# A change to a kernel

A Trainium2 kernel in Tile for eight cores. Each change is traced through the code before it is run; then its result is given, and at the end why.

## The inputs

From the reference program:

~~~python
kernel_name = 'mk_audio_tower_d1_tok_audfeat1024_r4_b118d9'
~~~

The reference program's inputs, by name, type and shape, before any split over the cores:

~~~text
x: bfloat16 [64, 80, 125]
L0_tok_W: bfloat16 [640, 256]
L0_tok_b: bfloat16 [256]
L0_tok_gamma: bfloat16 [256]
L0_tok_beta: bfloat16 [256]
L0_attn_w_q: bfloat16 [256, 256]
L0_attn_w_k: bfloat16 [256, 256]
L0_attn_w_v: bfloat16 [256, 256]
L0_attn_w_o: bfloat16 [256, 256]
L0_ffn_gate_w: bfloat16 [8, 256]
L0_ffn_gate_b: bfloat16 [8]
L0_ffn_w1: bfloat16 [8, 256, 1024]
L0_ffn_b1: bfloat16 [8, 1024]
L0_ffn_w2: bfloat16 [8, 1024, 256]
L0_ffn_b2: bfloat16 [8, 256]
~~~

## The kernel

This version passes the check below.

~~~python
import numpy as np
import concourse.bass as bass
from concourse import mybir
F32 = mybir.dt.float32
BF16 = mybir.dt.bfloat16
FP16 = mybir.dt.float16
ALU = mybir.AluOpType
ACT = mybir.ActivationFunctionType
AX = mybir.AxisListType
P = 128
D = 256
NE = 8
H = 1024
NB = 4
S = 30
EPS = 1e-5
RMAGIC = 1536.0
def input_shard_spec():
    return {"x": (("core_a", "core_b", "hbm"), None, None)}
def _consts():
    c = np.zeros((P, 128 + 128 + 8), np.float32)
    for p in range(P):
        for q in range(P):
            if p // 32 == q // 32 and p % 32 < S:
                c[p, q] = 1.0 / S
    c[:, 128:256] = np.eye(P)
    for p in range(P):
        c[p, 256] = 1.0 if (p // 16) % 2 == 0 else 0.0
        c[p, 257] = 1.0 if (p // 16) % 2 == 1 else 0.0
        c[p, 258 + p // 32] = 1.0 if p % 32 < S else 0.0
    return c
def kernel(tc, ins, outs):
    nc = tc.nc
    out = outs[0]
    V, A, G, T, SP = nc.vector, nc.scalar, nc.gpsimd, nc.tensor, nc.sync
    ctab = nc.inline_tensor(_consts(), "ctab")
    with (
        tc.sbuf_pool(name="cst", bufs=1) as cst,
        tc.sbuf_pool(name="wk", bufs=2) as wk,
        tc.sbuf_pool(name="sm", bufs=2) as sm,
        tc.sbuf_pool(name="hp", bufs=3) as hp,
        tc.psum_pool(name="ps", bufs=4) as ps,
    ):
        A.preload_act_table_set("natural_log_exp_and_others")
        xs = []
        for c in range(2):
            xt = cst.tile([80, NB + 1, 128], BF16, name=f"x{c}")
            V.memset(xt[:, 0:NB, 125:128], 0.0)
            V.memset(xt[:, NB, 0:8], 0.0)
            SP.dma_start(
                xt[:, 0:NB, 0:125],
                ins["x"][c * NB:(c + 1) * NB].rearrange("b m t -> m b t"),
            )
            xs.append(xt)
        wt = cst.tile([80, 8, D], BF16, name="wt")
        A.dma_start(wt[:], ins["L0_tok_W"].rearrange("(m f) d -> m f d", f=8))
        brow = cst.tile([1, D], BF16, name="brow")
        A.dma_start(brow[:], ins["L0_tok_b"][None, :])
        ct = cst.tile([P, 264], F32, name="ct")
        A.dma_start(ct[:], ctab[:, :])
        gam = cst.tile([P, D], BF16, name="gam")
        bet = cst.tile([P, D], BF16, name="bet")
        G.dma_start(gam[:], ins["L0_tok_gamma"][None, :].broadcast_to([P, D]))
        G.dma_start(bet[:], ins["L0_tok_beta"][None, :].broadcast_to([P, D]))
        wall = cst.tile([P, 4, 2, D], BF16, name="wall")
        for i, n in enumerate("qkvo"):
            SP.dma_start(wall[:, i], ins[f"L0_attn_w_{n}"].rearrange("(o p) i -> p o i", p=P))
        gw = cst.tile([NE, D], BF16, name="gw")
        G.dma_start(gw[:], ins["L0_ffn_gate_w"][:, :])
        gb = cst.tile([1, NE], BF16, name="gb")
        G.dma_start(gb[:], ins["L0_ffn_gate_b"][None, :])
        b1r = cst.tile([64, P], BF16, name="b1r")
        G.dma_start(b1r[:], ins["L0_ffn_b1"].rearrange("e (m p) -> (e m) p", p=P))
        b2r = cst.tile([NE, D], BF16, name="b2r")
        G.dma_start(b2r[:], ins["L0_ffn_b2"][:, :])
        w1s, w2s = [], []
        for e in range(NE):
            w1t = cst.tile([P, 2, H], BF16, name=f"w1_{e}")
            SP.dma_start(w1t[:], ins["L0_ffn_w1"][e].rearrange("(k p) h -> p k h", p=P))
            w2t = cst.tile([P, 8, D], BF16, name=f"w2_{e}")
            SP.dma_start(w2t[:], ins["L0_ffn_w2"][e].rearrange("(m p) o -> p m o", p=P))
            w1s.append(w1t)
            w2s.append(w2t)
        ones = cst.tile([1, P], BF16, name="ones")
        V.memset(ones[:], 1.0)
        onesf = cst.tile([P, P], F32, name="onesf")
        V.memset(onesf[:], 1.0)
        epst = cst.tile([P, 1], F32, name="epst")
        V.memset(epst[:], EPS)
        blk = ct[:, 0:128]
        idf = ct[:, 128:256]
        idb = cst.tile([P, P], BF16, name="idb")
        V.tensor_copy(idb[:], idf)
        asum = cst.tile([P, 4], F32, name="asum")
        for i in range(4):
            if i < 2:
                V.tensor_reduce(asum[:, i:i + 1], wall[:, i], AX.XY, ALU.add, apply_absolute_value=True)
            else:
                junk = wk.tile([P, 2, D], BF16, name="junk")
                A.activation(junk[:], wall[:, i], ACT.Abs, accum_out=asum[:, i:i + 1])
        psm = ps.tile([P, 4], F32, tag="mm", name="psm")
        T.matmul(psm[:], onesf[:], asum[:], start=True, stop=True)
        wm = cst.tile([P, 4], F32, name="wm")
        V.tensor_scalar(wm[:], psm[:], 1.0 / (D * D), 1e-5, ALU.mult, ALU.max)
        thr = cst.tile([P, 4], F32, name="thr")
        V.tensor_scalar(thr[:], wm[:], 0.5, None, ALU.mult)
        nthr = cst.tile([P, 4], F32, name="nthr")
        V.tensor_scalar(nthr[:], wm[:], -0.5, None, ALU.mult)
        qks = cst.tile([P, 1], F32, name="qks")
        V.tensor_scalar(qks[:], wm[:, 0:1], wm[:, 1:2], 0.25, ALU.mult, ALU.mult)
        wT = []
        for i in range(4):
            neg = wk.tile([P, 2 * D], BF16, name="neg")
            V.tensor_scalar(neg[:], wall[:, i].rearrange("p a b -> p (a b)"), nthr[:, i:i + 1], None, ALU.is_lt)
            ter = wk.tile([P, 2, D], BF16, name="ter")
            V.scalar_tensor_tensor(ter[:].rearrange("p a b -> p (a b)"), wall[:, i].rearrange("p a b -> p (a b)"),
                                   thr[:, i:i + 1], neg[:], ALU.is_gt, ALU.subtract)
            pt = ps.tile([P, 2, D], BF16, tag="mm", name="pt")
            for k in range(2):
                for o in range(2):
                    T.transpose(pt[:, k, o * P:(o + 1) * P], ter[:, o, k * P:(k + 1) * P], idb[:])
            wtt = cst.tile([P, 2, D], BF16, name=f"wT{i}")
            A.copy(wtt[:], pt[:])
            wT.append(wtt)
        gwT = cst.tile([P, 2, NE], BF16, name="gwT")
        pg = ps.tile([P, 2, NE], BF16, tag="mm", name="pg")
        for k in range(2):
            T.transpose(pg[:, k], gw[:, k * P:(k + 1) * P], idb[:NE, :NE])
        A.copy(gwT[:], pg[:])
        b1T = cst.tile([P, 64], F32, name="b1T")
        pb = ps.tile([P, 64], BF16, tag="mm", name="pb")
        T.transpose(pb[:], b1r[:], idb[:64, :64])
        A.copy(b1T[:], pb[:])
        def rsq(dst, src, scale=-0.5):
            ln = sm.tile([P, 1], F32, name="ln")
            A.activation(ln[:], src, ACT.Ln, bias=epst[:])
            A.activation(dst, ln[:], ACT.Exp, scale=scale)
        def quantize(cen, rb, cmax, c):
            am = sm.tile([P, 1], F32, name="am")
            V.tensor_scalar(am[:], cmax, rb, 1e-5, ALU.mult, ALU.max)
            rc = sm.tile([P, 1], F32, name="rc")
            V.reciprocal(rc[:], am[:])
            qs = sm.tile([P, 1], F32, name="qs")
            V.tensor_scalar(qs[:], rc[:], rb, 127.0, ALU.mult, ALU.mult)
            dq = sm.tile([P, 1], F32, name="dq")
            V.tensor_scalar(dq[:], am[:], 1.0 / 127.0, None, ALU.mult)
            qi = wk.tile([P, D], FP16, name="qi")
            V.tensor_scalar(qi[:], cen, qs[:], RMAGIC, ALU.mult, ALU.add)
            y = wk.tile([P, D], BF16, name="y")
            V.tensor_scalar(y[:], qi[:], RMAGIC, dq[:], ALU.subtract, ALU.mult)
            return y
        hs, KT2, QT, vms = [], [], [], []
        for c in range(2):
            p0 = ps.tile([P, D], F32, tag="mm", name="p0")
            T.matmul(p0[:], ones[:], brow[:], start=True, stop=False)
            for f in range(8):
                lh = xs[c][:].rearrange("m b t -> m (b t)")[:, f:f + 512:4]
                T.matmul(p0[:], lh, wt[:, f], start=False, stop=(f == 7))
            st = sm.tile([P, 6], F32, name="st")
            V.bn_stats(st[:], p0[:])
            mv = sm.tile([P, 2], F32, name="mv")
            V.bn_aggr(mv[:], st[:])
            r0 = sm.tile([P, 1], F32, name="r0")
            rsq(r0[:], mv[:, 1:2])
            t0 = wk.tile([P, D], F32, name="t0")
            V.scalar_tensor_tensor(t0[:], p0[:], mv[:, 0:1], gam[:], ALU.subtract, ALU.mult)
            h = cst.tile([P, D], F32, name=f"h{c}")
            V.scalar_tensor_tensor(h[:], t0[:], r0[:], bet[:], ALU.mult, ALU.add)
            hs.append(h)
            st2 = sm.tile([P, 6], F32, name="st2")
            V.bn_stats(st2[:], h[:])
            mv2 = sm.tile([P, 2], F32, name="mv2")
            V.bn_aggr(mv2[:], st2[:])
            r2 = sm.tile([P, 1], F32, name="r2")
            rsq(r2[:], mv2[:, 1:2])
            cen = wk.tile([P, D], F32, name="cen")
            V.tensor_scalar(cen[:], h[:], mv2[:, 0:1], None, ALU.subtract)
            cmax = sm.tile([P, 1], F32, name="cmax")
            V.tensor_reduce(cmax[:], cen[:], AX.X, ALU.max, apply_absolute_value=True)
            rat = sm.tile([P, 1], F32, name="rat")
            V.tensor_scalar(rat[:], mv2[:, 1:2], r2[:], r2[:], ALU.mult, ALU.mult)
            pv = ps.tile([P, 1], F32, tag="mm", name="pv")
            T.matmul(pv[:], blk, rat[:], start=True, stop=True)
            rb = sm.tile([P, 1], F32, name="rb")
            rsq(rb[:], pv[:])
            s1 = sm.tile([P, 1], F32, name="s1")
            V.tensor_scalar(s1[:], rb[:], r2[:], None, ALU.mult)
            y = quantize(cen[:], s1[:], cmax[:], c)
            pt = ps.tile([P, 2, P], BF16, tag="mm", name="pt2")
            for k in range(2):
                T.transpose(pt[:, k], y[:, k * P:(k + 1) * P], idb[:])
            yT = wk.tile([P, 2, P], BF16, name="yT")
            A.copy(yT[:], pt[:])
            pk = ps.tile([P, 2, P], F32, tag="mm", name="pk")
            pq = ps.tile([P, 2, P], F32, tag="mm", name="pq")
            for pp, w in ((pk, 1), (pq, 0)):
                for j in range(2):
                    for k in range(2):
                        T.matmul(pp[:, j], wT[w][:, k, j * P:(j + 1) * P], yT[:, k], start=(k == 0), stop=(k == 1))
            kt = wk.tile([P, 2, 2, P], BF16, name="kt")
            V.tensor_scalar(kt[:, 0], pk[:], ct[:, 256:257], None, ALU.mult)
            A.activation(kt[:, 1], pk[:], ACT.Copy, scale=ct[:, 257:258])
            qt = wk.tile([P, 2, P], BF16, name="qt")
            A.copy(qt[:], pq[:])
            KT2.append(kt)
            QT.append(qt)
            pvv = ps.tile([P, D], F32, tag="mm", name="pvv")
            for k in range(2):
                T.matmul(pvv[:], yT[:, k], wT[2][:, k], start=(k == 0), stop=(k == 1))
            vm = wk.tile([P, NB, 16, 17], BF16, name="vm")
            vb = wk.tile([P, 16, 17], BF16, name="vb")
            G.memset(vb[:, :, 16:17], 1.0)
            A.copy(vb[:, :, 0:16], pvv[:].rearrange("p (h d) -> p h d", h=16))
            for b in range(NB):
                G.tensor_scalar(vm[:, b], vb[:], ct[:, 258 + b:259 + b], None, ALU.mult)
            vms.append(vm)
        xnT = cst.tile([P, 2, 2, P], BF16, name="xnT")
        accs, gates = [], []
        with tc.psum_pool(name="psc", bufs=1) as psc:
            sc_ps = []
            for c in range(2):
                sc = psc.tile([P, 4, 512], F32, name="sc")
                for g in range(4):
                    for b in range(NB):
                        for j in range(2):
                            T.matmul(
                                sc[32 * b:32 * b + 32, g, j * 64:j * 64 + 60].rearrange("p (i k) -> p i k", i=2),
                                QT[c][32 * g:32 * g + 32, j, 32 * b:32 * b + 32],
                                KT2[c][32 * g:32 * g + 32, :, j, 32 * b:32 * b + S],
                                start=True, stop=True, tile_position=(32 * g, 32 * b),
                            )
                sv = sc[:, :, 0:128].rearrange("p g (j x) -> p g j x", j=2)[:, :, :, 0:60].rearrange(
                    "p g j (i k) -> p g j i k", i=2)
                mx = wk.tile([P, 4, 2, 2], F32, name="mx")
                sub = wk.tile([P, 4, 2, 2, 32], BF16, name="sub")
                if c == 0 or c == 1:
                    G.memset(sub[:], 0.0)
                for j in range(2):
                    V.tensor_reduce(mx[:, :, j], sv[:, :, j], AX.X, ALU.max)
                    V.tensor_tensor(sub[:, :, j, :, 0:S], sv[:, :, j],
                                    mx[:, :, j].unsqueeze(3).broadcast_to([P, 4, 2, S]), ALU.subtract)
                pe = wk.tile([P, 16, 32], BF16, name="pe")
                A.activation(pe[:], sub[:].rearrange("p g j i k -> p (g j i) k"), ACT.Exp, scale=qks[:])
                pT = wk.tile([P, 16, 32], BF16, name="pT")
                V.transpose(pT[:].rearrange("p h k -> p (h k)"), pe[:].rearrange("p h k -> p (h k)"))
                po = ps.tile([P, 16, 17], F32, tag="mm", name="po")
                for g in range(4):
                    for j in range(2):
                        for i in range(2):
                            hh = j * 8 + g * 2 + i
                            sl = g * 4 + j * 2 + i
                            for b in range(NB):
                                T.matmul(po[32 * b:32 * b + 32, hh], pT[:, sl], vms[c][:, b, hh],
                                         start=True, stop=True, tile_position=(0, 32 * b))
                ri = sm.tile([P, 16], F32, name="ri")
                V.reciprocal(ri[:], po[:, :, 16])
                rim = sm.tile([P, 16], F32, name="rim")
                V.tensor_scalar(rim[:], ri[:], wm[:, 2:3], None, ALU.mult)
                o = wk.tile([P, D], F32, name="o")
                V.tensor_tensor(o[:].rearrange("p (h d) -> p h d", h=16), po[:, :, 0:16],
                                rim[:].unsqueeze(2).broadcast_to([P, 16, 16]), ALU.mult)
                st = sm.tile([P, 6], F32, name="sto")
                V.bn_stats(st[:], o[:])
                mv = sm.tile([P, 2], F32, name="mvo")
                V.bn_aggr(mv[:], st[:])
                me = sm.tile([P, 2], F32, name="me")
                V.tensor_copy(me[:, 0:1], mv[:, 0:1])
                V.tensor_scalar(me[:, 1:2], mv[:, 0:1], mv[:, 0:1], mv[:, 1:2], ALU.mult, ALU.add)
                pv = ps.tile([P, 2], F32, tag="mm", name="pvo")
                T.matmul(pv[:], blk, me[:], start=True, stop=True)
                mb = sm.tile([P, 2], F32, name="mb")
                V.tensor_copy(mb[:], pv[:])
                vb_ = sm.tile([P, 1], F32, name="vb_")
                nm2 = sm.tile([P, 1], F32, name="nm2")
                V.tensor_scalar(nm2[:], mb[:, 0:1], mb[:, 0:1], None, ALU.mult)
                V.tensor_scalar(vb_[:], mb[:, 1:2], nm2[:], 0.0, ALU.subtract, ALU.max)
                rb = sm.tile([P, 1], F32, name="rbo")
                rsq(rb[:], vb_[:])
                cen = wk.tile([P, D], F32, name="ceno")
                V.tensor_scalar(cen[:], o[:], mb[:, 0:1], None, ALU.subtract)
                cmax = sm.tile([P, 1], F32, name="cmaxo")
                V.tensor_reduce(cmax[:], cen[:], AX.X, ALU.max, apply_absolute_value=True)
                y = quantize(cen[:], rb[:], cmax[:], c)
                pt = ps.tile([P, 2, P], BF16, tag="mm", name="pt3")
                for k in range(2):
                    T.transpose(pt[:, k], y[:, k * P:(k + 1) * P], idb[:])
                yT = wk.tile([P, 2, P], BF16, name="yTo")
                A.copy(yT[:], pt[:])
                pw = ps.tile([P, D], F32, tag="mm", name="pw")
                for k in range(2):
                    T.matmul(pw[:], yT[:, k], wT[3][:, k], start=(k == 0), stop=(k == 1))
                h2 = cst.tile([P, D], F32, name=f"hh{c}")
                V.scalar_tensor_tensor(h2[:], pw[:], wm[:, 3:4], hs[c][:], ALU.mult, ALU.add)
                st = sm.tile([P, 6], F32, name="st3")
                V.bn_stats(st[:], h2[:])
                mv = sm.tile([P, 2], F32, name="mv3")
                V.bn_aggr(mv[:], st[:])
                r3 = sm.tile([P, 1], F32, name="r3")
                rsq(r3[:], mv[:, 1:2])
                xn = wk.tile([P, D], BF16, name="xn")
                V.tensor_scalar(xn[:], h2[:], mv[:, 0:1], r3[:], ALU.subtract, ALU.mult)
                pt = ps.tile([P, 2, P], BF16, tag="mm", name="pt4")
                for k in range(2):
                    T.transpose(pt[:, k], xn[:, k * P:(k + 1) * P], idb[:])
                A.copy(xnT[:, :, c], pt[:])
                pl = ps.tile([P, NE], F32, tag="mm", name="pl")
                T.matmul(pl[:], ones[:], gb[:], start=True, stop=False)
                for k in range(2):
                    T.matmul(pl[:], xnT[:, k, c], gwT[:, k], start=False, stop=(k == 1))
                m8 = sm.tile([P, 8], F32, name="m8")
                V.max(m8[:], pl[:])
                nm = sm.tile([P, 1], F32, name="nm")
                V.tensor_scalar(nm[:], m8[:, 0:1], -1.0, None, ALU.mult)
                ex = sm.tile([P, NE], F32, name="ex")
                es = sm.tile([P, 1], F32, name="es")
                A.activation(ex[:], pl[:], ACT.Exp, bias=nm[:], accum_out=es[:])
                er = sm.tile([P, 1], F32, name="er")
                V.reciprocal(er[:], es[:])
                mk = sm.tile([P, NE], F32, name="mk")
                V.tensor_scalar(mk[:], pl[:], m8[:, 1:2], er[:], ALU.is_ge, ALU.mult)
                gt = cst.tile([P, NE], F32, name=f"gt{c}")
                V.tensor_tensor(gt[:], mk[:], ex[:], ALU.mult)
                gates.append(gt)
                pgt = ps.tile([NE, P], F32, tag="mm", name="pgt")
                T.transpose(pgt[:], gt[:], idf)
                gT = wk.tile([NE, P], BF16, name="gT")
                A.copy(gT[:], pgt[:])
                pb2 = ps.tile([P, D], F32, tag="mm", name="pb2")
                T.matmul(pb2[:], gT[:], b2r[:], start=True, stop=True)
                ac = cst.tile([P, D], F32, name=f"acc{c}")
                V.tensor_tensor(ac[:], pb2[:], h2[:], ALU.add)
                accs.append(ac)
        mine = cst.tile([P, 2, D], BF16, name="mine")
        hbufs = []
        for i in range(3):
            hb = cst.tile([P, 8, 8, 32], BF16, name=f"hb{i}")
            G.memset(hb[:].rearrange("p a b c -> p (a b) c")[:, :, S:32], 0.0)
            hbufs.append(hb)
        xv = xnT[:].rearrange("p k c (b t) -> p k (c b) t", t=32)[:, :, :, 0:S]
        with tc.psum_pool(name="psh", bufs=4, reuse_waits="tile") as psh:
            for e in range(NE):
                hb = hbufs[e % 3]
                for m2 in range(4):
                    ph = psh.tile([P, 2, 240], F32, name="ph")
                    for mm in range(2):
                        m = m2 * 2 + mm
                        for k in range(2):
                            T.matmul(ph[:, mm].rearrange("p (b t) -> p b t", t=S),
                                     w1s[e][:, k, m * P:(m + 1) * P], xv[:, k], start=(k == 0), stop=(k == 1))
                    for mm in range(2):
                        m = m2 * 2 + mm
                        dst = hb[:, m, :, 0:S]
                        src = ph[:, mm].rearrange("p (b t) -> p b t", t=S)
                        bia = b1T[:, e * 8 + m:e * 8 + m + 1]
                        if mm == 0:
                            A.activation(dst, src, ACT.Relu, bias=bia)
                        else:
                            V.tensor_scalar(dst, src, bia, 0.0, ALU.add, ALU.max)
                for c in range(2):
                    py = ps.tile([P, D], F32, tag="mm", name="py")
                    for m in range(8):
                        T.matmul(py[:], hb[:, m, 4 * c:4 * c + 4].rearrange("p b t -> p (b t)"),
                                 w2s[e][:, m], start=(m == 0), stop=(m == 7))
                    dst = accs[c][:] if e < NE - 1 else mine[:, c]
                    V.scalar_tensor_tensor(dst, py[:], gates[c][:, e:e + 1], accs[c][:], ALU.mult, ALU.add)
        every = cst.tile([P, 8, 2 * D], BF16, name="every")
        with tc.collective(replica_groups=[list(range(8))], shared_outs=[every[:]], sems=1) as cc:
            (recv,) = cc.sems
            inc = cc.remote_dma_broadcast_einops(every[:], mine[:].rearrange("p c d -> p (c d)"),
                                                 remote_sem=recv, repeat="R p f -> S p R f")
            cc.wait_inc(recv, inc, acquire=[every[:]])
        ov = out.rearrange("(r c b) q d -> b q r c d", r=8, c=2)
        for b in range(NB):
            eng = SP if b % 2 == 0 else A
            eng.dma_start(ov[b], every[32 * b:32 * b + S].rearrange("q r (c d) -> q r c d", c=2))
~~~

## The check

Each version is built for the chip and then run in the instruction-level simulator with its race detector on. The run must end, and the outputs must be finite and agree with the reference within bounds. A version can fail by a data race, a semaphore race, a deadlock, NaN or inf, wrong values, a read of memory that it has not written, or a refusal by the build. The simulator fills memory that was never written with NaN and refuses most reads of bytes that still belong to an earlier tile. Tile gives a tile its slot at its first write; tiles of one tag take their slots in the order in which the code first writes them, while other ready work may be reordered; a deadlock over slots is found when the kernel is built.

## Change 1, to the kernel above

~~~diff
--- before.py
+++ after.py
@@ -15,14 +15,16 @@
 S = 30
 EPS = 1e-5
 RMAGIC = 1536.0
+NCT = 392
 def input_shard_spec():
     return {"x": (("core_a", "core_b", "hbm"), None, None)}
 def _consts():
-    c = np.zeros((P, 128 + 128 + 8), np.float32)
+    c = np.zeros((P, NCT), np.float32)
     for p in range(P):
         for q in range(P):
             if p // 32 == q // 32 and p % 32 < S:
                 c[p, q] = 1.0 / S
+                c[p, 264 + q] = 1.0
     c[:, 128:256] = np.eye(P)
     for p in range(P):
         c[p, 256] = 1.0 if (p // 16) % 2 == 0 else 0.0
@@ -37,299 +39,320 @@
     with (
         tc.sbuf_pool(name="cst", bufs=1) as cst,
         tc.sbuf_pool(name="wk", bufs=2) as wk,
-        tc.sbuf_pool(name="sm", bufs=2) as sm,
+        tc.sbuf_pool(name="sm", bufs=10) as sm,
         tc.sbuf_pool(name="hp", bufs=3) as hp,
-        tc.psum_pool(name="ps", bufs=4) as ps,
+        tc.psum_pool(name="ps", bufs=1) as ps,
     ):
         A.preload_act_table_set("natural_log_exp_and_others")
-        xs = []
+        xs = [cst.tile([80, NB + 1, 128], BF16, name=f"x{c}") for c in range(2)]
         for c in range(2):
-            xt = cst.tile([80, NB + 1, 128], BF16, name=f"x{c}")
-            V.memset(xt[:, 0:NB, 125:128], 0.0)
-            V.memset(xt[:, NB, 0:8], 0.0)
-            SP.dma_start(
-                xt[:, 0:NB, 0:125],
-                ins["x"][c * NB:(c + 1) * NB].rearrange("b m t -> m b t"),
-            )
-            xs.append(xt)
-        wt = cst.tile([80, 8, D], BF16, name="wt")
-        A.dma_start(wt[:], ins["L0_tok_W"].rearrange("(m f) d -> m f d", f=8))
-        brow = cst.tile([1, D], BF16, name="brow")
-        A.dma_start(brow[:], ins["L0_tok_b"][None, :])
-        ct = cst.tile([P, 264], F32, name="ct")
-        A.dma_start(ct[:], ctab[:, :])
-        gam = cst.tile([P, D], BF16, name="gam")
-        bet = cst.tile([P, D], BF16, name="bet")
-        G.dma_start(gam[:], ins["L0_tok_gamma"][None, :].broadcast_to([P, D]))
-        G.dma_start(bet[:], ins["L0_tok_beta"][None, :].broadcast_to([P, D]))
-        wall = cst.tile([P, 4, 2, D], BF16, name="wall")
-        for i, n in enumerate("qkvo"):
-            SP.dma_start(wall[:, i], ins[f"L0_attn_w_{n}"].rearrange("(o p) i -> p o i", p=P))
-        gw = cst.tile([NE, D], BF16, name="gw")
-        G.dma_start(gw[:], ins["L0_ffn_gate_w"][:, :])
-        gb = cst.tile([1, NE], BF16, name="gb")
-        G.dma_start(gb[:], ins["L0_ffn_gate_b"][None, :])
-        b1r = cst.tile([64, P], BF16, name="b1r")
-        G.dma_start(b1r[:], ins["L0_ffn_b1"].rearrange("e (m p) -> (e m) p", p=P))
-        b2r = cst.tile([NE, D], BF16, name="b2r")
-        G.dma_start(b2r[:], ins["L0_ffn_b2"][:, :])
-        w1s, w2s = [], []
-        for e in range(NE):
-            w1t = cst.tile([P, 2, H], BF16, name=f"w1_{e}")
-            SP.dma_start(w1t[:], ins["L0_ffn_w1"][e].rearrange("(k p) h -> p k h", p=P))
-            w2t = cst.tile([P, 8, D], BF16, name=f"w2_{e}")
-            SP.dma_start(w2t[:], ins["L0_ffn_w2"][e].rearrange("(m p) o -> p m o", p=P))
-            w1s.append(w1t)
-            w2s.append(w2t)
+            V.memset(xs[c][:, 0:NB, 125:128], 0.0)
+            V.memset(xs[c][:, NB, 0:8], 0.0)
         ones = cst.tile([1, P], BF16, name="ones")
         V.memset(ones[:], 1.0)
         onesf = cst.tile([P, P], F32, name="onesf")
         V.memset(onesf[:], 1.0)
         epst = cst.tile([P, 1], F32, name="epst")
         V.memset(epst[:], EPS)
+        wt = cst.tile([80, 8, D], BF16, name="wt")
+        brow = cst.tile([1, D], BF16, name="brow")
+        ct = cst.tile([P, NCT], F32, name="ct")
+        gam = cst.tile([P, D], BF16, name="gam")
+        bet = cst.tile([P, D], BF16, name="bet")
+        wall = cst.tile([P, 4, 2, D], BF16, name="wall")
+        gw = cst.tile([NE, D], BF16, name="gw")
+        gb = cst.tile([1, NE], BF16, name="gb")
+        b1r = cst.tile([64, P], BF16, name="b1r")
+        b2r = cst.tile([NE, D], BF16, name="b2r")
+        w1s = [cst.tile([P, 2, H], BF16, name=f"w1_{e}") for e in range(NE)]
+        w2s = [cst.tile([P, 8, D], BF16, name=f"w2_{e}") for e in range(NE)]
+        with tc.manual_schedule(engines={mybir.EngineType.SP, mybir.EngineType.Activation, mybir.EngineType.Pool}):
+            for c in range(2):
+                SP.dma_start(xs[c][:, 0:NB, 0:125], ins["x"][c * NB:(c + 1) * NB].rearrange("b m t -> m b t"))
+            A.dma_start(wt[:], ins["L0_tok_W"].rearrange("(m f) d -> m f d", f=8))
+            A.dma_start(brow[:], ins["L0_tok_b"][None, :])
+            A.dma_start(ct[:], ctab[:, :])
+            G.dma_start(gam[:], ins["L0_tok_gamma"][None, :].broadcast_to([P, D]))
+            G.dma_start(bet[:], ins["L0_tok_beta"][None, :].broadcast_to([P, D]))
+            for i, n in enumerate("qkvo"):
+                SP.dma_start(wall[:, i], ins[f"L0_attn_w_{n}"].rearrange("(o p) i -> p o i", p=P))
+            G.dma_start(gw[:], ins["L0_ffn_gate_w"][:, :])
+            G.dma_start(gb[:], ins["L0_ffn_gate_b"][None, :])
+            G.dma_start(b1r[:], ins["L0_ffn_b1"].rearrange("e (m p) -> (e m) p", p=P))
+            G.dma_start(b2r[:], ins["L0_ffn_b2"][:, :])
+            for e in range(NE):
+                SP.dma_start(w1s[e][:], ins["L0_ffn_w1"][e].rearrange("(k p) h -> p k h", p=P))
+                SP.dma_start(w2s[e][:], ins["L0_ffn_w2"][e].rearrange("(m p) o -> p m o", p=P))
+        idf = ct[:, 128:256]
         blk = ct[:, 0:128]
-        idf = ct[:, 128:256]
         idb = cst.tile([P, P], BF16, name="idb")
-        V.tensor_copy(idb[:], idf)
+        blh = cst.tile([P, P], FP16, name="blh")
         asum = cst.tile([P, 4], F32, name="asum")
-        for i in range(4):
-            if i < 2:
-                V.tensor_reduce(asum[:, i:i + 1], wall[:, i], AX.XY, ALU.add, apply_absolute_value=True)
-            else:
+        wm = cst.tile([P, 4], F32, name="wm")
+        thr = cst.tile([P, 4], F32, name="thr")
+        nthr = cst.tile([P, 4], F32, name="nthr")
+        qks = cst.tile([P, 1], F32, name="qks")
+        wT = [cst.tile([P, 2, D], BF16, name=f"wT{i}") for i in range(4)]
+        gwT = cst.tile([P, 2, NE], BF16, name="gwT")
+        b1T = cst.tile([P, 64], F32, name="b1T")
+        def weights():
+            V.tensor_copy(idb[:], idf)
+            V.tensor_copy(blh[:], ct[:, 264:392])
+            for i in range(4):
                 junk = wk.tile([P, 2, D], BF16, name="junk")
                 A.activation(junk[:], wall[:, i], ACT.Abs, accum_out=asum[:, i:i + 1])
-        psm = ps.tile([P, 4], F32, tag="mm", name="psm")
-        T.matmul(psm[:], onesf[:], asum[:], start=True, stop=True)
-        wm = cst.tile([P, 4], F32, name="wm")
-        V.tensor_scalar(wm[:], psm[:], 1.0 / (D * D), 1e-5, ALU.mult, ALU.max)
-        thr = cst.tile([P, 4], F32, name="thr")
-        V.tensor_scalar(thr[:], wm[:], 0.5, None, ALU.mult)
-        nthr = cst.tile([P, 4], F32, name="nthr")
-        V.tensor_scalar(nthr[:], wm[:], -0.5, None, ALU.mult)
-        qks = cst.tile([P, 1], F32, name="qks")
-        V.tensor_scalar(qks[:], wm[:, 0:1], wm[:, 1:2], 0.25, ALU.mult, ALU.mult)
-        wT = []
-        for i in range(4):
-            neg = wk.tile([P, 2 * D], BF16, name="neg")
-            V.tensor_scalar(neg[:], wall[:, i].rearrange("p a b -> p (a b)"), nthr[:, i:i + 1], None, ALU.is_lt)
-            ter = wk.tile([P, 2, D], BF16, name="ter")
-            V.scalar_tensor_tensor(ter[:].rearrange("p a b -> p (a b)"), wall[:, i].rearrange("p a b -> p (a b)"),
-                                   thr[:, i:i + 1], neg[:], ALU.is_gt, ALU.subtract)
-            pt = ps.tile([P, 2, D], BF16, tag="mm", name="pt")
-            for k in range(2):
-                for o in range(2):
-                    T.transpose(pt[:, k, o * P:(o + 1) * P], ter[:, o, k * P:(k + 1) * P], idb[:])
-            wtt = cst.tile([P, 2, D], BF16, name=f"wT{i}")
-            A.copy(wtt[:], pt[:])
-            wT.append(wtt)
-        gwT = cst.tile([P, 2, NE], BF16, name="gwT")
-        pg = ps.tile([P, 2, NE], BF16, tag="mm", name="pg")
-        for k in range(2):
-            T.transpose(pg[:, k], gw[:, k * P:(k + 1) * P], idb[:NE, :NE])
-        A.copy(gwT[:], pg[:])
-        b1T = cst.tile([P, 64], F32, name="b1T")
-        pb = ps.tile([P, 64], BF16, tag="mm", name="pb")
-        T.transpose(pb[:], b1r[:], idb[:64, :64])
-        A.copy(b1T[:], pb[:])
-        def rsq(dst, src, scale=-0.5):
-            ln = sm.tile([P, 1], F32, name="ln")
-            A.activation(ln[:], src, ACT.Ln, bias=epst[:])
-            A.activation(dst, ln[:], ACT.Exp, scale=scale)
-        def quantize(cen, rb, cmax, c):
-            am = sm.tile([P, 1], F32, name="am")
-            V.tensor_scalar(am[:], cmax, rb, 1e-5, ALU.mult, ALU.max)
-            rc = sm.tile([P, 1], F32, name="rc")
-            V.reciprocal(rc[:], am[:])
-            qs = sm.tile([P, 1], F32, name="qs")
-            V.tensor_scalar(qs[:], rc[:], rb, 127.0, ALU.mult, ALU.mult)
-            dq = sm.tile([P, 1], F32, name="dq")
-            V.tensor_scalar(dq[:], am[:], 1.0 / 127.0, None, ALU.mult)
+            yield
+            psm = ps.tile([P, 4], F32, tag="mm2", name="psm")
+            T.matmul(psm[:], onesf[:], asum[:], start=True, stop=True)
+            V.tensor_scalar(wm[:], psm[:], 1.0 / (D * D), 1e-5, ALU.mult, ALU.max)
+            V.tensor_scalar(thr[:], wm[:], 0.5, None, ALU.mult)
+            V.tensor_scalar(nthr[:], wm[:], -0.5, None, ALU.mult)
+            V.tensor_scalar(qks[:], wm[:, 0:1], wm[:, 1:2], 0.25, ALU.mult, ALU.mult)
+            yield
+            for i in (1, 0, 2, 3):
+                wv = wall[:, i].rearrange("p a b -> p (a b)")
+                neg = wk.tile([P, 2 * D], BF16, name="neg")
+                V.tensor_scalar(neg[:], wv, nthr[:, i:i + 1], None, ALU.is_lt)
+                yield
+                ter = wk.tile([P, 2, D], BF16, name="ter")
+                V.scalar_tensor_tensor(ter[:].rearrange("p a b -> p (a b)"), wv,
+                                       thr[:, i:i + 1], neg[:], ALU.is_gt, ALU.subtract)
+                pt = ps.tile([P, 2, D], BF16, tag="mm2", name="pt")
+                for k in range(2):
+                    for o in range(2):
+                        T.transpose(pt[:, k, o * P:(o + 1) * P], ter[:, o, k * P:(k + 1) * P], idb[:])
+                A.copy(wT[i][:], pt[:])
+                yield
+            pg = ps.tile([P, 2, NE], BF16, tag="mm2", name="pg")
+            for k in range(2):
+                T.transpose(pg[:, k], gw[:, k * P:(k + 1) * P], idb[:NE, :NE])
+            A.copy(gwT[:], pg[:])
+            pb = ps.tile([P, 64], BF16, tag="mm2", name="pb")
+            T.transpose(pb[:], b1r[:], idb[:64, :64])
+            A.copy(b1T[:], pb[:])
+        xnT = cst.tile([P, 2, 2, P], BF16, name="xnT")
+        accs = [None, None]
+        gates = [None, None]
+        LQ = float(np.log(1e-5 / 127.0))
+        lqt = cst.tile([P, 1], F32, name="lqt")
+        V.memset(lqt[:], LQ)
+        def small(n=1, dt=F32):
+            return sm.tile([P, n], dt, name=f"s{n}", tag=f"s{n}{dt}")
+        def stats(src):
+            st = small(6)
+            V.bn_stats(st[:], src)
+            mv = small(2)
+            V.bn_aggr(mv[:], st[:])
+            return mv
+        def lnv(src, scale=1.0):
+            l = small()
+            A.activation(l[:], src, ACT.Ln, bias=epst[:], scale=scale)
+            return l
+        def expv(l, scale, bias=0.0):
+            r = small()
+            A.activation(r[:], l, ACT.Exp, scale=scale, bias=bias)
+            return r
+        def quant(c, cen, cm, fl, s1):
+            m = small()
+            V.tensor_scalar(m[:], cm, fl, None, ALU.max)
+            qs = small()
+            V.reciprocal(qs[:], m[:])
+            dq = small()
+            V.tensor_scalar(dq[:], m[:], s1, None, ALU.mult)
             qi = wk.tile([P, D], FP16, name="qi")
             V.tensor_scalar(qi[:], cen, qs[:], RMAGIC, ALU.mult, ALU.add)
             y = wk.tile([P, D], BF16, name="y")
             V.tensor_scalar(y[:], qi[:], RMAGIC, dq[:], ALU.subtract, ALU.mult)
             return y
-        hs, KT2, QT, vms = [], [], [], []
-        for c in range(2):
-            p0 = ps.tile([P, D], F32, tag="mm", name="p0")
+        def tpose(c, y, dst):
+            pt = ps.tile([P, 2, P], BF16, tag=f"mm{c}", name="ptp")
+            for k in range(2):
+                T.transpose(pt[:, k], y[:, k * P:(k + 1) * P], idb[:])
+            A.copy(dst, pt[:])
+        def chunk(c):
+            mm = f"mm{c}"
+            p0 = ps.tile([P, D], F32, tag=mm, name="p0")
             T.matmul(p0[:], ones[:], brow[:], start=True, stop=False)
             for f in range(8):
                 lh = xs[c][:].rearrange("m b t -> m (b t)")[:, f:f + 512:4]
                 T.matmul(p0[:], lh, wt[:, f], start=False, stop=(f == 7))
-            st = sm.tile([P, 6], F32, name="st")
-            V.bn_stats(st[:], p0[:])
-            mv = sm.tile([P, 2], F32, name="mv")
-            V.bn_aggr(mv[:], st[:])
-            r0 = sm.tile([P, 1], F32, name="r0")
-            rsq(r0[:], mv[:, 1:2])
+            yield
+            mv = stats(p0[:])
             t0 = wk.tile([P, D], F32, name="t0")
             V.scalar_tensor_tensor(t0[:], p0[:], mv[:, 0:1], gam[:], ALU.subtract, ALU.mult)
+            r0 = expv(lnv(mv[:, 1:2])[:], -0.5)
+            yield
             h = cst.tile([P, D], F32, name=f"h{c}")
             V.scalar_tensor_tensor(h[:], t0[:], r0[:], bet[:], ALU.mult, ALU.add)
-            hs.append(h)
-            st2 = sm.tile([P, 6], F32, name="st2")
-            V.bn_stats(st2[:], h[:])
-            mv2 = sm.tile([P, 2], F32, name="mv2")
-            V.bn_aggr(mv2[:], st2[:])
-            r2 = sm.tile([P, 1], F32, name="r2")
-            rsq(r2[:], mv2[:, 1:2])
+            yield
+            mv2 = stats(h[:])
+            l1 = lnv(mv2[:, 1:2])
+            rr = expv(l1[:], -1.0)
             cen = wk.tile([P, D], F32, name="cen")
             V.tensor_scalar(cen[:], h[:], mv2[:, 0:1], None, ALU.subtract)
-            cmax = sm.tile([P, 1], F32, name="cmax")
+            rat = small(1, FP16)
+            V.tensor_scalar(rat[:], mv2[:, 1:2], rr[:], None, ALU.mult)
+            yield
+            pv = ps.tile([P, 1], F32, tag=mm, name="pv")
+            T.matmul(pv[:], blh[:], rat[:], start=True, stop=True)
+            cmax = small()
             V.tensor_reduce(cmax[:], cen[:], AX.X, ALU.max, apply_absolute_value=True)
-            rat = sm.tile([P, 1], F32, name="rat")
-            V.tensor_scalar(rat[:], mv2[:, 1:2], r2[:], r2[:], ALU.mult, ALU.mult)
-            pv = ps.tile([P, 1], F32, tag="mm", name="pv")
-            T.matmul(pv[:], blk, rat[:], start=True, stop=True)
-            rb = sm.tile([P, 1], F32, name="rb")
-            rsq(rb[:], pv[:])
-            s1 = sm.tile([P, 1], F32, name="s1")
-            V.tensor_scalar(s1[:], rb[:], r2[:], None, ALU.mult)
-            y = quantize(cen[:], s1[:], cmax[:], c)
-            pt = ps.tile([P, 2, P], BF16, tag="mm", name="pt2")
-            for k in range(2):
-                T.transpose(pt[:, k], y[:, k * P:(k + 1) * P], idb[:])
+            cm = small()
+            V.tensor_scalar(cm[:], cmax[:], 1.0 / 127.0, None, ALU.mult)
+            hb_ = small()
+            V.tensor_scalar(hb_[:], l1[:], 0.5, LQ, ALU.mult, ALU.add)
+            hn_ = small()
+            V.tensor_scalar(hn_[:], l1[:], -0.5, None, ALU.mult)
+            l2 = lnv(pv[:], 1.0 / S)
+            fl = expv(l2[:], 0.5, hb_[:])
+            s1 = expv(l2[:], -0.5, hn_[:])
+            yield
+            y = quant(c, cen[:], cm[:], fl[:], s1[:])
+            yield
             yT = wk.tile([P, 2, P], BF16, name="yT")
-            A.copy(yT[:], pt[:])
-            pk = ps.tile([P, 2, P], F32, tag="mm", name="pk")
-            pq = ps.tile([P, 2, P], F32, tag="mm", name="pq")
+            tpose(c, y, yT[:])
+            yield
+            pk = ps.tile([P, 2, P], F32, tag=mm, name="pk")
+            pq = ps.tile([P, 2, P], F32, tag=mm, name="pq")
             for pp, w in ((pk, 1), (pq, 0)):
                 for j in range(2):
                     for k in range(2):
                         T.matmul(pp[:, j], wT[w][:, k, j * P:(j + 1) * P], yT[:, k], start=(k == 0), stop=(k == 1))
             kt = wk.tile([P, 2, 2, P], BF16, name="kt")
             V.tensor_scalar(kt[:, 0], pk[:], ct[:, 256:257], None, ALU.mult)
-            A.activation(kt[:, 1], pk[:], ACT.Copy, scale=ct[:, 257:258])
             qt = wk.tile([P, 2, P], BF16, name="qt")
             A.copy(qt[:], pq[:])
-            KT2.append(kt)
-            QT.append(qt)
-            pvv = ps.tile([P, D], F32, tag="mm", name="pvv")
+            A.activation(kt[:, 1], pk[:], ACT.Copy, scale=ct[:, 257:258])
+            pvv = ps.tile([P, D], F32, tag=mm, name="pvv")
             for k in range(2):
                 T.matmul(pvv[:], yT[:, k], wT[2][:, k], start=(k == 0), stop=(k == 1))
+            yield
             vm = wk.tile([P, NB, 16, 17], BF16, name="vm")
             vb = wk.tile([P, 16, 17], BF16, name="vb")
             G.memset(vb[:, :, 16:17], 1.0)
             A.copy(vb[:, :, 0:16], pvv[:].rearrange("p (h d) -> p h d", h=16))
             for b in range(NB):
-                G.tensor_scalar(vm[:, b], vb[:], ct[:, 258 + b:259 + b], None, ALU.mult)
-            vms.append(vm)
-        xnT = cst.tile([P, 2, 2, P], BF16, name="xnT")
-        accs, gates = [], []
+                G.tensor_scalar(vm[:, b], vb[:], ct[:, 258 + b:259 + b], 0.0, ALU.mult, ALU.add)
+            sc = psc.tile([P, 4, 512], F32, name="sc")
+            for b in range(NB):
+                for j in range(2):
+                    for g in range(4):
+                        T.matmul(
+                            sc[32 * b:32 * b + 32, g, j * 60:j * 60 + 60].rearrange("p (i k) -> p i k", i=2),
+                            qt[32 * g:32 * g + 32, j, 32 * b:32 * b + 32],
+                            kt[32 * g:32 * g + 32, :, j, 32 * b:32 * b + S],
+                            start=True, stop=True, tile_position=(32 * g, 32 * b),
+                        )
+            yield
+            sv = sc[:, :, 0:120].rearrange("p g (x k) -> p g x k", k=S)
+            mx = wk.tile([P, 4, 4], F32, name="mx")
+            V.tensor_reduce(mx[:], sv, AX.X, ALU.max)
+            sub = subs[c]
+            V.tensor_tensor(sub[:, :, :, 0:S], sv, mx[:].unsqueeze(3).broadcast_to([P, 4, 4, S]), ALU.subtract)
+            pe = wk.tile([P, 16 * 32], BF16, name="pe")
+            A.activation(pe[:], sub[:].rearrange("p g x k -> p (g x k)"), ACT.Exp, scale=qks[:])
+            yield
+            pT = wk.tile([P, 16, 32], BF16, name="pT")
+            V.transpose(pT[:].rearrange("p h k -> p (h k)"), pe[:])
+            po = ps.tile([P, 16, 17], F32, tag=mm, name="po")
+            for sl in range(16):
+                g, j, i = sl // 4, (sl // 2) % 2, sl % 2
+                hh = j * 8 + g * 2 + i
+                for b in range(NB):
+                    T.matmul(po[32 * b:32 * b + 32, hh], pT[:, sl], vm[:, b, hh],
+                             start=True, stop=True, tile_position=(0, 32 * b))
+            yield
+            ri = small(16)
+            V.reciprocal(ri[:], po[:, :, 16])
+            rim = small(16)
+            V.tensor_scalar(rim[:], ri[:], wm[:, 2:3], None, ALU.mult)
+            o = wk.tile([P, D], F32, name="o")
+            V.tensor_tensor(o[:].rearrange("p (h d) -> p h d", h=16), po[:, :, 0:16],
+                            rim[:].unsqueeze(2).broadcast_to([P, 16, 16]), ALU.mult)
+            yield
+            mv = stats(o[:])
+            me = small(2)
+            V.tensor_copy(me[:, 0:1], mv[:, 0:1])
+            V.tensor_scalar(me[:, 1:2], mv[:, 0:1], mv[:, 0:1], mv[:, 1:2], ALU.mult, ALU.add)
+            pv = ps.tile([P, 2], F32, tag=mm, name="pvo")
+            T.matmul(pv[:], blk, me[:], start=True, stop=True)
+            yield
+            mb = small(2)
+            V.tensor_copy(mb[:], pv[:])
+            cen = wk.tile([P, D], F32, name="ceno")
+            V.tensor_scalar(cen[:], o[:], mb[:, 0:1], None, ALU.subtract)
+            nm2 = small()
+            V.tensor_scalar(nm2[:], mb[:, 0:1], mb[:, 0:1], None, ALU.mult)
+            vbt = small()
+            V.tensor_scalar(vbt[:], mb[:, 1:2], nm2[:], 0.0, ALU.subtract, ALU.max)
+            l2 = lnv(vbt[:])
+            fl = expv(l2[:], 0.5, lqt[:])
+            s1 = expv(l2[:], -0.5)
+            cmax = small()
+            V.tensor_reduce(cmax[:], cen[:], AX.X, ALU.max, apply_absolute_value=True)
+            cm = small()
+            V.tensor_scalar(cm[:], cmax[:], 1.0 / 127.0, None, ALU.mult)
+            yield
+            y = quant(c, cen[:], cm[:], fl[:], s1[:])
+            yield
+            yT = wk.tile([P, 2, P], BF16, name="yTo")
+            tpose(c, y, yT[:])
+            yield
+            pw = ps.tile([P, D], F32, tag=mm, name="pw")
+            for k in range(2):
+                T.matmul(pw[:], yT[:, k], wT[3][:, k], start=(k == 0), stop=(k == 1))
+            h2 = cst.tile([P, D], F32, name=f"hh{c}")
+            V.scalar_tensor_tensor(h2[:], pw[:], wm[:, 3:4], h[:], ALU.mult, ALU.add)
+            yield
+            mv = stats(h2[:])
+            r3 = expv(lnv(mv[:, 1:2])[:], -0.5)
+            yield
+            xn = wk.tile([P, D], BF16, name="xn")
+            V.tensor_scalar(xn[:], h2[:], mv[:, 0:1], r3[:], ALU.subtract, ALU.mult)
+            yield
+            tpose(c, xn, xnT[:, :, c])
+            pl = ps.tile([P, NE], F32, tag=mm, name="pl")
+            T.matmul(pl[:], ones[:], gb[:], start=True, stop=False)
+            for k in range(2):
+                T.matmul(pl[:], xnT[:, k, c], gwT[:, k], start=False, stop=(k == 1))
+            yield
+            m8 = small(8)
+            V.max(m8[:], pl[:])
+            nm = small()
+            V.tensor_scalar(nm[:], m8[:, 0:1], -1.0, None, ALU.mult)
+            ex = small(NE)
+            es = small()
+            A.activation(ex[:], pl[:], ACT.Exp, bias=nm[:], accum_out=es[:])
+            er = small()
+            V.reciprocal(er[:], es[:])
+            mk = small(NE)
+            V.tensor_scalar(mk[:], pl[:], m8[:, 1:2], er[:], ALU.is_ge, ALU.mult)
+            gt = cst.tile([P, NE], F32, name=f"gt{c}")
+            V.tensor_tensor(gt[:], mk[:], ex[:], ALU.mult)
+            gates[c] = gt
+            yield
+            pgt = ps.tile([NE, P], F32, tag=mm, name="pgt")
+            T.transpose(pgt[:], gt[:], idf)
+            gT = wk.tile([NE, P], BF16, name="gT")
+            A.copy(gT[:], pgt[:])
+            pb2 = ps.tile([P, D], F32, tag=mm, name="pb2")
+            T.matmul(pb2[:], gT[:], b2r[:], start=True, stop=True)
+            ac = cst.tile([P, D], F32, name=f"acc{c}")
+            V.tensor_tensor(ac[:], pb2[:], h2[:], ALU.add)
+            accs[c] = ac
+        subs = []
+        for c in range(2):
+            sb = cst.tile([P, 4, 4, 32], FP16, name=f"sub{c}")
+            G.memset(sb[:, :, :, S:32], 0.0)
+            subs.append(sb)
         with tc.psum_pool(name="psc", bufs=1) as psc:
-            sc_ps = []
-            for c in range(2):
-                sc = psc.tile([P, 4, 512], F32, name="sc")
-                for g in range(4):
-                    for b in range(NB):
-                        for j in range(2):
-                            T.matmul(
-                                sc[32 * b:32 * b + 32, g, j * 64:j * 64 + 60].rearrange("p (i k) -> p i k", i=2),
-                                QT[c][32 * g:32 * g + 32, j, 32 * b:32 * b + 32],
-                                KT2[c][32 * g:32 * g + 32, :, j, 32 * b:32 * b + S],
-                                start=True, stop=True, tile_position=(32 * g, 32 * b),
-                            )
-                sv = sc[:, :, 0:128].rearrange("p g (j x) -> p g j x", j=2)[:, :, :, 0:60].rearrange(
-                    "p g j (i k) -> p g j i k", i=2)
-                mx = wk.tile([P, 4, 2, 2], F32, name="mx")
-                sub = wk.tile([P, 4, 2, 2, 32], BF16, name="sub")
-                if c == 0 or c == 1:
-                    G.memset(sub[:], 0.0)
-                for j in range(2):
-                    V.tensor_reduce(mx[:, :, j], sv[:, :, j], AX.X, ALU.max)
-                    V.tensor_tensor(sub[:, :, j, :, 0:S], sv[:, :, j],
-                                    mx[:, :, j].unsqueeze(3).broadcast_to([P, 4, 2, S]), ALU.subtract)
-                pe = wk.tile([P, 16, 32], BF16, name="pe")
-                A.activation(pe[:], sub[:].rearrange("p g j i k -> p (g j i) k"), ACT.Exp, scale=qks[:])
-                pT = wk.tile([P, 16, 32], BF16, name="pT")
-                V.transpose(pT[:].rearrange("p h k -> p (h k)"), pe[:].rearrange("p h k -> p (h k)"))
-                po = ps.tile([P, 16, 17], F32, tag="mm", name="po")
-                for g in range(4):
-                    for j in range(2):
-                        for i in range(2):
-                            hh = j * 8 + g * 2 + i
-                            sl = g * 4 + j * 2 + i
-                            for b in range(NB):
-                                T.matmul(po[32 * b:32 * b + 32, hh], pT[:, sl], vms[c][:, b, hh],
-                                         start=True, stop=True, tile_position=(0, 32 * b))
-                ri = sm.tile([P, 16], F32, name="ri")
-                V.reciprocal(ri[:], po[:, :, 16])
-                rim = sm.tile([P, 16], F32, name="rim")
-                V.tensor_scalar(rim[:], ri[:], wm[:, 2:3], None, ALU.mult)
-                o = wk.tile([P, D], F32, name="o")
-                V.tensor_tensor(o[:].rearrange("p (h d) -> p h d", h=16), po[:, :, 0:16],
-                                rim[:].unsqueeze(2).broadcast_to([P, 16, 16]), ALU.mult)
-                st = sm.tile([P, 6], F32, name="sto")
-                V.bn_stats(st[:], o[:])
-                mv = sm.tile([P, 2], F32, name="mvo")
-                V.bn_aggr(mv[:], st[:])
-                me = sm.tile([P, 2], F32, name="me")
-                V.tensor_copy(me[:, 0:1], mv[:, 0:1])
-                V.tensor_scalar(me[:, 1:2], mv[:, 0:1], mv[:, 0:1], mv[:, 1:2], ALU.mult, ALU.add)
-                pv = ps.tile([P, 2], F32, tag="mm", name="pvo")
-                T.matmul(pv[:], blk, me[:], start=True, stop=True)
-                mb = sm.tile([P, 2], F32, name="mb")
-                V.tensor_copy(mb[:], pv[:])
-                vb_ = sm.tile([P, 1], F32, name="vb_")
-                nm2 = sm.tile([P, 1], F32, name="nm2")
-                V.tensor_scalar(nm2[:], mb[:, 0:1], mb[:, 0:1], None, ALU.mult)
-                V.tensor_scalar(vb_[:], mb[:, 1:2], nm2[:], 0.0, ALU.subtract, ALU.max)
-                rb = sm.tile([P, 1], F32, name="rbo")
-                rsq(rb[:], vb_[:])
-                cen = wk.tile([P, D], F32, name="ceno")
-                V.tensor_scalar(cen[:], o[:], mb[:, 0:1], None, ALU.subtract)
-                cmax = sm.tile([P, 1], F32, name="cmaxo")
-                V.tensor_reduce(cmax[:], cen[:], AX.X, ALU.max, apply_absolute_value=True)
-                y = quantize(cen[:], rb[:], cmax[:], c)
-                pt = ps.tile([P, 2, P], BF16, tag="mm", name="pt3")
-                for k in range(2):
-                    T.transpose(pt[:, k], y[:, k * P:(k + 1) * P], idb[:])
-                yT = wk.tile([P, 2, P], BF16, name="yTo")
-                A.copy(yT[:], pt[:])
-                pw = ps.tile([P, D], F32, tag="mm", name="pw")
-                for k in range(2):
-                    T.matmul(pw[:], yT[:, k], wT[3][:, k], start=(k == 0), stop=(k == 1))
-                h2 = cst.tile([P, D], F32, name=f"hh{c}")
-                V.scalar_tensor_tensor(h2[:], pw[:], wm[:, 3:4], hs[c][:], ALU.mult, ALU.add)
-                st = sm.tile([P, 6], F32, name="st3")
-                V.bn_stats(st[:], h2[:])
-                mv = sm.tile([P, 2], F32, name="mv3")
-                V.bn_aggr(mv[:], st[:])
-                r3 = sm.tile([P, 1], F32, name="r3")
-                rsq(r3[:], mv[:, 1:2])
-                xn = wk.tile([P, D], BF16, name="xn")
-                V.tensor_scalar(xn[:], h2[:], mv[:, 0:1], r3[:], ALU.subtract, ALU.mult)
-                pt = ps.tile([P, 2, P], BF16, tag="mm", name="pt4")
-                for k in range(2):
-                    T.transpose(pt[:, k], xn[:, k * P:(k + 1) * P], idb[:])
-                A.copy(xnT[:, :, c], pt[:])
-                pl = ps.tile([P, NE], F32, tag="mm", name="pl")
-                T.matmul(pl[:], ones[:], gb[:], start=True, stop=False)
-                for k in range(2):
-                    T.matmul(pl[:], xnT[:, k, c], gwT[:, k], start=False, stop=(k == 1))
-                m8 = sm.tile([P, 8], F32, name="m8")
-                V.max(m8[:], pl[:])
-                nm = sm.tile([P, 1], F32, name="nm")
-                V.tensor_scalar(nm[:], m8[:, 0:1], -1.0, None, ALU.mult)
-                ex = sm.tile([P, NE], F32, name="ex")
-                es = sm.tile([P, 1], F32, name="es")
-                A.activation(ex[:], pl[:], ACT.Exp, bias=nm[:], accum_out=es[:])
-                er = sm.tile([P, 1], F32, name="er")
-                V.reciprocal(er[:], es[:])
-                mk = sm.tile([P, NE], F32, name="mk")
-                V.tensor_scalar(mk[:], pl[:], m8[:, 1:2], er[:], ALU.is_ge, ALU.mult)
-                gt = cst.tile([P, NE], F32, name=f"gt{c}")
-                V.tensor_tensor(gt[:], mk[:], ex[:], ALU.mult)
-                gates.append(gt)
-                pgt = ps.tile([NE, P], F32, tag="mm", name="pgt")
-                T.transpose(pgt[:], gt[:], idf)
-                gT = wk.tile([NE, P], BF16, name="gT")
-                A.copy(gT[:], pgt[:])
-                pb2 = ps.tile([P, D], F32, tag="mm", name="pb2")
-                T.matmul(pb2[:], gT[:], b2r[:], start=True, stop=True)
-                ac = cst.tile([P, D], F32, name=f"acc{c}")
-                V.tensor_tensor(ac[:], pb2[:], h2[:], ALU.add)
-                accs.append(ac)
+            gens = [chunk(0), chunk(1), weights()]
+            while gens:
+                for g_ in list(gens):
+                    try:
+                        next(g_)
+                    except StopIteration:
+                        gens.remove(g_)
         mine = cst.tile([P, 2, D], BF16, name="mine")
         hbufs = []
         for i in range(3):
@@ -357,7 +380,7 @@
                         else:
                             V.tensor_scalar(dst, src, bia, 0.0, ALU.add, ALU.max)
                 for c in range(2):
-                    py = ps.tile([P, D], F32, tag="mm", name="py")
+                    py = ps.tile([P, D], F32, tag=f"mm{c}", name="py")
                     for m in range(8):
                         T.matmul(py[:], hb[:, m, 4 * c:4 * c + 4].rearrange("p b t -> p (b t)"),
                                  w2s[e][:, m], start=(m == 0), stop=(m == 7))
~~~

### Trace

1. Hunks in order.
 - `NCT = 392`: the constant table gains columns 264..391, a ones-block pattern, `c[p, 264 + q] = 1.0`.
 - Pools: `sm` goes from 2 to 10 bufs, `ps` from 4 to 1 with tags `mm0`, `mm1`, `mm2`.
 - Loads: constant tiles are created first, and the DMAs move into a `manual_schedule` block for SP, Activation and Pool.
 - `weights()`: ternary weight work becomes a generator writing `idb`, `blh`, `asum`, `wm`, `thr`, `nthr`, `qks`, `wT[0..3]`, `gwT`, `b1T`.
 - Helpers `small`, `stats`, `lnv`, `expv`, `quant`, `tpose`; `lqt` is memset.
 - `chunk(c)`: the two chunk loops become one generator; `sc` packs columns `j * 60`; `sub` becomes constant `subs[c]` in FP16.
 - Driver: `gens = [chunk(0), chunk(1), weights()]`, one `next` each per round.
 - FFN: `py` takes tag `mm{c}`.

2. Constants. The last new column is 264 + 127 = 391, inside 392, and `ct` is `[P, NCT]`, matching `A.dma_start(ct[:], ctab[:, :])`. `blh` reads `ct[:, 264:392]`, 128 columns. Rows with p % 32 >= 30 keep zeros, so padded tokens do not enter the sum. The factor 1/S returns in `lnv(pv[:], 1.0 / S)`. FP16 holds 1.0 and 0.0 exactly. Closed.

3. PSUM space. `ps` has three tags of one bank each: the largest tile is `pt [P, 2, 256]` BF16 or `p0 [P, 256]` F32, 1 KiB each; `pk` is 1 KiB. That is 3 banks. `sc` is 4 x 512 F32, 4 banks: total 7 of 8. Afterwards `psh` has 4 tiles of one bank, again 7. Closed.

4. Does one buffer per tag close a cycle? `pk` and `pq` both use `mm{c}`. `pq` must wait until `pk` is read by `V.tensor_scalar(kt[:, 0], pk[:], ...)` and `A.activation(kt[:, 1], pk[:], ...)`. The second is written after `A.copy(qt[:], pq[:])`. Kept in written order on ScalarE this would be a cycle, but this code lies outside `manual_schedule`, and ready work may be reordered: the activation needs only `pk`, so it can go ahead of the copy. `sc` with one buffer: chunk 1's first write needs chunk 0's `V.tensor_reduce(mx[:], sv, ...)` and the subtract, which need only VectorE and chunk 0's own matmuls. No cycle shows.

5. The `s1` float tag in `sm`, 10 slots. In chunk segment 5 each chunk writes `cmax`, `cm`, `hb_`, `hn_`, `l2`, `fl`, `s1`. After chunk 0's segment only `cm`, `fl`, `s1` stay live, plus chunk 1's `l1`. Chunk 1 then adds `cmax` (dead after `cm`), `cm`, `hb_`, `hn_`, `l2`, `fl`, `s1`. With `l1` and `cmax` released, the peak is 3 + 6 = 9, within 10 when slots come from a free pool. If slots were taken as a strict ring, the eleventh tile after chunk 0's `cm` would wait on a read by a later tile of the same tag; the free-pool reading does not have this. Left as a small risk.

6. Arithmetic of `quant`. `fl` is exp(0.5·l2 + 0.5·l1 + LQ), i.e. (1e-5/127) divided by `s1`, where `s1` = exp(-0.5·l2 - 0.5·l1). `m = max(cmax/127, fl)`, `qs = 1/m`, `dq = m·s1`. This equals the old 127·rb/am and am/127. In the attention half the same holds with `lqt`. Closed.

7. `sc` and `sub`. `j * 60 + 60` reaches 120, and `sv` splits `0:120` as 4 groups of 30; x = j·2 + i, so slot sl = g·4 + j·2 + i, matching `g, j, i = sl // 4, (sl // 2) % 2, sl % 2`. Pads of `subs[c]` are memset once at `S:32` and never overwritten. Closed. Row tiles g go to separate banks (`sc[..., g, ...]`), so they do not access the same PSUM bank at the same time, which the Trainium skill's PSUM page forbids for different row tiles.

8. Does each generator read what `weights()` has already written in the traced order? The round order is `for g_ in list(gens)`: chunk 0, then chunk 1, then weights. Segments of `weights`, divided by its `yield` lines:
 - 1: `idb`, `blh`, `asum`.
 - 2: `psm`, `wm`, `thr`, `nthr`, `qks`.
 - loop `for i in (1, 0, 2, 3)` with two yields per trip: 3 is `neg` for 1; 4 is `ter` and `A.copy(wT[1])`; 5 is `neg` for 0; 6 writes `wT[0]`; 7 is `neg` for 2; 8 writes `wT[2]`; 9 is `neg` for 3; 10 writes `wT[3]`.
 - 11: `gwT`, `b1T`.

9. Segments of `chunk`: 1 `p0`; 2 `mv`, `t0`, `r0`; 3 `h`; 4 `rr`, `cen`, `rat`; 5 `pv` to `s1`; 6 `quant`; 7 `tpose` into `yT`; 8 `pk`, `pq`, `kt`, `qt`, `pvv`; 9 `vm`, `sc`; 10 `pe`; 11 `po`; 12 `o`; 13 `pvo`; 14 `mb` to `cm`; 15 `quant`; 16 `tpose`; 17 `pw`.
 - `blh`: read in round 5, written in round 1. Closed.
 - `idb`: read in round 7, written in round 1. Closed.
 - `wT[1]`, `wT[0]`: read in round 8, written in rounds 4 and 6. Closed.
 - `qks`: read 10, written 2. `wm`: read 12, written 2. `wT[3]`: read 17, written 10. `gwT` is read in round 20, written 11. Closed.
 - `wT[2]`: read in chunk segment 8 by `T.matmul(pvv[:], yT[:, k], wT[2][:, k], ...)`; written in weights segment 8.

10. Same round number, so the order inside round 8 decides. `list(gens)` gives chunk 0 first: its `pvv` matmuls are issued; chunk 1 issues its own; only then does `weights` resume and issue `A.copy(wT[i][:], pt[:])` with i = 2. Could an earlier generator have ended and shifted positions? No: none has finished by round 8, and removal would not advance `weights`. Could a yield between `pq` and `pvv` push `pvv` to round 9? The next `yield` stands after the `pvv` loop, so no. Both chunks read `wT[2]` before its first write.

11. Does dependency tracking repair it? Dependencies follow the order in which instructions are traced. The reads come first, so the later copy becomes a write after read, never a producer of those reads. `wT[2]` has no earlier writer: only `cst.tile(...)` names it, and a tile has its slot only at its first write. The `pvv` operand is therefore an unwritten tile. Whether the builder stops on it or the simulator finds NaN bytes, the primary fault is a read of memory never written.

12. Rest, briefly. FFN `py` under `mm{c}` follows the chunk tiles in order. The collective and output DMAs are unchanged. No further fault found.

13. Ranking: step 10 is certain on every schedule and met at the first V projection; the slot-ring risk of step 5 is only conditional. The forecast is failure by reading `wT[2]` before any write, with an outside possibility that the build reports it as a cycle over the unassigned slot.

Verdict before the run: it reads memory that it has not written, or goes out of bounds (chance of passing: 4 in 100).

### Result

The version read memory that it had not written, or went out of bounds.

~~~text
concourse.bass_interp.WorkerFailure: Worker process crashed during simulation: 1 (exit code 1), 2 (exit code 1), 3 (exit code 1), 4 (exit code 1), 5 (exit code 1), 6 (exit code 1), 7 (exit code 1), 8 (exit code 1)
Worker 1 raised RuntimeError: Attempt to read data for sbuf tensor wT2_191 (id: 46) accessed memory that's uninitialized
(The other workers' errors are in this exception's `raised`, and on stderr.)
~~~

## Trying a fix

Step 10 found it: the unwritten tensor `wT2_191` (id 46) is `wT[2]`, read by both chunks' `pvv` matmuls. One `yield` before `pvv` puts those reads in round 9, after the round 8 copy, and keeps the generator order.

~~~diff
--- before.py
+++ after.py
@@ -224,4 +224,5 @@
             A.copy(qt[:], pq[:])
             A.activation(kt[:, 1], pk[:], ACT.Copy, scale=ct[:, 257:258])
+            yield
             pvv = ps.tile([P, D], F32, tag=mm, name="pvv")
             for k in range(2):
~~~

`weights()` is unchanged, so `wT[2]` is copied in round 8 and read in round 9. Later chunk segments move one round later, which only widens the distance to `wT[3]` and `gwT`. No tile or PSUM bank is added, and the order of first writes within `mm0`, `mm1` and the `s1` tag stays the same. The remaining risk is a fault hidden so far: the single `sc` buffer, the ten small slots, or the FP16 rounding. Chance of passing: 86 in 100.

The patched version passed the check.

The pass confirms the cause: one `yield` makes the copy into `wT[2]` precede both chunks' reads in traced order. It does not show how near any bound the values lie, and the patched version was not run on a chip. The patch cures the fault and keeps every part of the change; it gives up only the place of `pvv` and the later segments, one round later. By the code, listing `weights()` first in `gens` would also serve.

## Why change 1 failed

The deciding rule, from Tile's tracking of accesses in the order traced, is that a read gets no dependency on a writer that comes later. In the kernel before the change the loop that appends every `wtt` stood before the `for c in range(2)` loop that holds the `pvv` matmul, so every writer was traced first.

A chip would be harmed (not run): by the code's order, V would be computed from whatever bytes lay there.

The trace in hindsight. The forecast was right. Step 10 decided it, on the segment counts of steps 8 and 9.

Step 3 is false in "the largest tile is `pt [P, 2, 256]` BF16 or `p0 [P, 256]` F32, 1 KiB each": `po` is 16 x 17 x 4 = 1088 bytes per partition, still one bank, so the total of 7 stands.

Step 5 is false in "the eleventh tile after chunk 0's `cm`": in a ring of 10 the reuse is by the tenth tile after it, chunk 1's `l2`.

Steps 4 and 5 rested partly on a guess about slot behaviour. The failing version reached simulation and the patched version, with the same slots and the same order of first writes within each chunk's tags, passed, so no deadlock over slots was there.

To carry over. When straight-line code is split into generators driven round by round, count the segments up to each tile's first write and first read. Where the read falls in an earlier round, it is traced before its writer. Where both fall in the same round and in different generators, the order in the driver's list decides.
